# A change to a kernel

A Trainium2 kernel in raw Bass. Each change is traced through the code before it is run; then its result is given, and at the end why.

## The inputs

The reference program's inputs, by name, type and shape:

~~~text
L0_attn_x: float32 [8, 1024, 128]
L0_attn_W_in: float32 [512, 128]
L0_attn_conv_w: float32 [256, 4]
L0_attn_conv_b: float32 [256]
L0_attn_W_x: float32 [96, 256]
L0_attn_W_dt: float32 [256, 64]
L0_attn_b_dt: float32 [256]
L0_attn_A_log: float32 [256, 16]
L0_attn_Dp: float32 [256]
L0_attn_W_out: float32 [128, 256]
L0_ffn_Wqkv: float32 [384, 128]
L0_ffn_bqkv: float32 [384]
L0_ffn_Wo: float32 [128, 128]
L0_ffn_bo: float32 [128]
L0_ffn_g1: float32 [128]
L0_ffn_be1: float32 [128]
L0_ffn_g2: float32 [128]
L0_ffn_be2: float32 [128]
L0_ffn_Wg: float32 [8, 128]
L0_ffn_W1: float32 [8, 128, 512]
L0_ffn_b1: float32 [8, 512]
L0_ffn_W2: float32 [8, 512, 128]
L0_ffn_b2: float32 [8, 128]
~~~

## The kernel

This version passes the check below. Parts that the changes do not touch are left out, as marked.

~~~python
from contextlib import ExitStack
import concourse.bass as bass
from concourse import mybir
ALU = mybir.AluOpType
ACT = mybir.ActivationFunctionType
AX = mybir.AxisListType
F32 = mybir.dt.float32
BF16 = mybir.dt.bfloat16
I32 = mybir.dt.int32
P = 128
SEQS, LENGTH, D = 8, 1024, 128
DI, NST, RANK, TAPS = 256, 16, 64, 4
HEADS, HD, EXPERTS, DF = 4, 32, 8, 512
EPS = 1e-5
HALF = 512
STEPS = SEQS * LENGTH // HALF
CH = DI // P
TT = HALF // P
RING = 4
AT = {"stats": 0, "root": 0, "norm": 1, "carry_in": 1, "transpose": 2, "xnT": 2, "xcp0": 2, "xc0": 3,
      "skip": 3, "xc1": 4, "xcp1": 4, "gate": 4, "z0": 5, "tap0_0": 5, "tap0_1": 5, "z1": 6, "tap1": 6,
      "tap2": 6, "tap3": 8, "carry_out": 8, "silu": 8, "split": 9, "dbc": 10, "res": 10, "mid": 10,
# ... lines 23 to 34 stand in the diff
        cw = chan[:, 0:CH * TAPS].rearrange("p (c k) -> p c k", c=CH)
        cb, bdt, dpw = (chan[:, CH * (TAPS + i):CH * (TAPS + i + 1)] for i in range(3))
        alog = chan[:, CH * (TAPS + 3):].rearrange("p (c n) -> p c n", c=CH)
        w_x = sb("w_x", [P, CH, P])
        w_dt = sb("w_dt", [P, DI])
        aneg = sb("aneg", [P, CH, NST])
        w_out = sb("w_out", [P, CH, D])
        xin = sb("xin", [P, TT, D])
        stat = sb("stat", [P, TT, 6])
        mv = sb("mv", [P, TT, 2])
        vare = sb("vare", [P, TT])
        rstd = sb("rstd", [P, TT])
        nmean = sb("nmean", [P, TT])
        shift = sb("shift", [P, TT])
        xn = sb("xn", [P, TT, D])
        xnT = sb("xnT", [P, HALF])
        xcp = sb("xcp", [P, CH, TAPS - 1 + HALF])
# ... lines 52 to 57 stand in the diff
        xc = sb("xc", [P, 2, CH, HALF])
        zs = sb("zs", [P, 2, CH, HALF])
        delta = sb("delta", [P, 2, CH, HALF])
        u = sb("u", [P, 2, CH, HALF])
        bcs = sb("bcs", [96, 2, HALF], BF16)
        hstate = sb("hstate", [P, (STEPS + SEQS) * NST * CH])
        ccarry = sb("ccarry", [P, STEPS + SEQS, CH, TAPS - 1])
        abuf = sb("abuf", [P, RING, CH, HALF])
        bx = sb("bx", [P, 2, CH, HALF])
        hbuf = sb("hbuf", [P, RING, CH, HALF])
        crep = sb("crep", [P, RING, HALF])
        cm = sb("cm", [P, RING, CH, HALF])
        xres = sb("xres", [P, TT, D])
        yd = sb("yd", [P, CH, HALF])
        yg = sb("yg", [P, CH, HALF])
        tstat = sb("tstat", [P, TT, 6])
        tmv = sb("tmv", [P, TT, 2])
        tvare = sb("tvare", [P, TT])
        trstd = sb("trstd", [P, TT])
        tnmean = sb("tnmean", [P, TT])
# ... lines 78 to 90 left out
        s_frstd = sem("front_rstd")
        s_xn = sem("xn_normed")
        s_tp = sem("xn_transposed")
        s_xnT = sem("xnT_copied")
        s_xcp_mm = sem("xc_projected")
        s_z_mm = sem("z_projected")
        s_xcp = sem("xcp_copied")
        s_cc = sem("carry_copied")
        s_tap0 = sem("tap0_done")
        s_tap = sem("taps_done")
        s_silu = sem("silu_done")
        s_dbc = sem("dbc_projected")
        s_hi = sem("bc_hi_split")
        s_dlow = sem("dlow_copied")
        s_res = sem("bc_residual")
        s_mid = sem("bc_mid_split")
        s_bcs = sem("bc_split")
        s_dt = sem("dt_projected")
        s_sp = sem("softplus_parts")
        s_spln = sem("softplus_log")
# ... lines 111 to 119 stand in the diff
        s_cm = sem("cm_ready")
        s_y = sem("y_summed")
        s_yd = sem("yd_ready")
        s_yg = sem("yg_ready")
        s_om = sem("out_projected")
        s_tstat = sem("tail_stats")
        s_tvar = sem("tail_variance")
        s_trstd = sem("tail_rstd")
        s_on = sem("out_normed")
        s_xres = sem("xres_loaded")
        s_x1 = sem("x1_ready")
        s_x1st = sem("x1_stored")
        block = ctx.enter_context(nc.Block())
        NW = 6
        x_t = x.rearrange("(g t p) d -> g p t d", t=TT, p=P)
        x1_t = x1.rearrange("(t a g l) d -> g t a l d", t=TT, a=P // 16, g=STEPS)
        def parity(g):
            return (g if isinstance(g, int) else g.guaranteed_mod_val) % 2
        def run_steps(part, engine):
            part(0, True, False)
            with engine.Fori(0, (STEPS - 2) // 2) as pair:
                part(pair * 2 + 1, False, False)
                part(pair * 2 + 2, False, False)
            part(STEPS - 1, False, True)
        @block.sync
        def _(sp):
            for dst, src in ((w_in[:, :], w_in_t),
                             (w_x[:, :, 0:32], w_x_t[:, RANK:RANK + 32].rearrange("(c p) r -> p c r", p=P)),
                             (w_x[:, :, 64:128], w_x_t[:, 0:RANK].rearrange("(c p) r -> p c r", p=P)),
                             (w_dt[64:128, :], w_dt_t),
                             (chan[:, :], per_channel),
                             (w_out[:, :, :], w_out_t.rearrange("(c p) d -> p c d", p=P))):
                sp.dma_start(dst, src).then_inc(s_w, 16)
            def load_x(f):
                sp.dma_start(xin[:, :, :], x_t[bass.ds(f, 1)].rearrange("o p t d -> (o p) t d")).then_inc(s_xin, 16)
            def store_x1(t):
# ... lines 156 to 181 stand in the diff
        @block.tensor
        def _(pe):
            def f_transpose(f):
                pe.wait_ge(s_xn, f + 1)
                if not isinstance(f, int) or f >= 1:
                    pe.wait_ge(s_sp, 2 * f)
                for t in range(TT):
                    mm = pe.transpose(m1[:, t * P:(t + 1) * P], xn[:, t, :], ident[:, :])
                mm.then_inc(s_tp, 1)
            def f_xc(f, c):
                if c == 0:
                    pe.wait_ge(s_xnT, f + 1)
                else:
                    pe.wait_ge(s_xcp, 2 * f + 1)
                pe.matmul(m1[:, :], w_in[:, c * P:(c + 1) * P], xnT[:, :],
                          start=True, stop=True).then_inc(s_xcp_mm, 1)
            def f_z(f, c):
                if c == 0:
                    pe.wait_ge(s_xcp, 2 * f + 2)
                elif not isinstance(f, int) or f >= 1:
# ... lines 202 to 204 left out
                pe.matmul((m1, m0)[c][:, :], w_in[:, DI + c * P:DI + (c + 1) * P], xnT[:, :],
                          start=True, stop=True).then_inc(s_z_mm, 1)
            def f_dbc(f):
                pe.wait_ge(s_silu, 4 * f + 4)
                for c in range(CH):
                    mm = pe.matmul(m1[:, :], w_x[:, c, :], xc[:, parity(f), c, :], start=c == 0, stop=c == CH - 1)
                mm.then_inc(s_dbc, 1)
            def f_dt(f, c):
                pe.wait_ge(s_dlow, f + 1)
                if c == 1:
                    pe.wait_ge(s_res, f + 1)
                pe.matmul((m0, m1)[c][:, :], w_dt[64:128, c * P:(c + 1) * P], dlow[64:128, :],
                          start=True, stop=True).then_inc(s_dt, 1)
            def spread(g, n):
                k = g * NST + n
                early = isinstance(g, int) and k < 2
                if n == 0:
                    pe.wait_ge(s_bcs, g + 1)
                if not early:
# ... lines 224 to 232 stand in the diff
                    pe.wait_ge(s_yd, 2 * g)
                for c in range(CH):
                    mm = pe.matmul(ps_y[c][:, :], ident[:, :], cm[:, n % RING, c, :],
                                   start=n == 0, stop=n == NST - 1)
                mm.then_inc(s_y, 1)
            def t_project(t):
                pe.wait_ge(s_yg, t + 1)
                if isinstance(t, int) and t >= STEPS - 2:
                    pe.wait_ge(s_on, t)
                else:
                    pe.wait_ge(s_sp, 2 * t + 5)
                for j in range(TT):
                    for c in range(CH):
                        mm = pe.matmul(m0[:, j * P:(j + 1) * P], yg[:, c, j * P:(j + 1) * P], w_out[:, c, :],
                                       start=c == 0, stop=c == CH - 1)
                mm.then_inc(s_om, 1)
            def front_at(f, n):
                for at, part in (("transpose", lambda: f_transpose(f)), ("xc0", lambda: f_xc(f, 0)),
                                 ("xc1", lambda: f_xc(f, 1)), ("z0", lambda: f_z(f, 0)), ("z1", lambda: f_z(f, 1)),
# ... lines 252 to 254 left out
            def step(g, first, last):
                for n in range(NST):
                    if n < NST - 1:
                        spread(g, n + 1)
                    elif not last:
                        spread(g + 1, 0)
                    if not last:
                        front_at(g + 1, n)
                    if n >= 3:
                        sum_state(g, n - 3)
                    elif not first:
                        sum_state(g - 1, NST - 3 + n)
                    if n == AT["project"] and not first:
                        t_project(g - 1)
# ... lines 269 to 274 left out
            run_steps(step, pe)
            for n in range(NST - 3, NST):
                sum_state(STEPS - 1, n)
            t_project(STEPS - 1)
        @block.scalar
        def _(act):
            def f_norm(f):
# ... lines 282 to 287 left out
                i.then_inc(s_xn, 1)
            def t_norm(t):
                act.wait_ge(s_trstd, 2 * t + 2)
                if not isinstance(t, int) or t >= 1:
                    act.wait_ge(s_x1, t)
# ... lines 293 to 296 left out
            def f_xnT(f):
# ... lines 298 to 300 left out
                act.activation(xnT[:, :], m1[:, :], ACT.Copy).then_inc(s_xnT, 1)
            def f_xcp(f, c):
# ... lines 303 to 306 left out
                act.activation(xcp[:, c, TAPS - 1:], m1[:, :], ACT.Copy).then_inc(s_xcp, 1)
            def f_tap0(f, c):
                act.wait_ge(s_xcp, 2 * f + 1 + c)
                act.wait_ge(s_cc, 2 * f + 1)
                if not isinstance(f, int) or f >= 1:
                    act.wait_ge(s_silu, 4 * f)
                act.activation(cacc[:, c, :], xcp[:, c, 0:HALF], ACT.Identity,
                               bias=cb[:, c:c + 1], scale=cw[:, c, 0:1]).then_inc(s_tap0, 1)
            def f_silu(f):
                act.wait_ge(s_z_mm, 2 * f + 2)
                if not isinstance(f, int) or f >= 2:
                    act.wait_ge(s_yg, f - 1)
                    act.wait_ge(s_u, f - 1)
                for c in range(CH):
                    act.activation(zs[:, parity(f), c, :], (m1, m0)[c][:, :], ACT.Silu).then_inc(s_silu, 1)
                for c in range(CH):
                    act.wait_ge(s_tap, 6 * f + 5 + c)
                    act.activation(xc[:, parity(f), c, :], cacc[:, c, :], ACT.Silu).then_inc(s_silu, 1)
                act.preload_act_table_set(LN_SET)
            def f_split(f):
# ... lines 327 to 333 stand in the diff
                act.activation(dlow[64:128, :], m1[64:128, :], ACT.Copy).then_inc(s_dlow, 1)
            def f_mid(f):
                bcf = bcs[:, parity(f), :]
                act.wait_ge(s_res, f + 1)
                if not isinstance(f, int) or f >= 1:
                    act.wait_ge(s_bcs, f)
                act.activation(mid0[:, :], res1[:, :], ACT.Copy).then_inc(s_mid, 1)
                act.activation(bcf[32:64, :], res1[:, :], ACT.Copy).then_inc(s_mid, 1)
            def f_softplus(f, c):
                act.wait_ge(s_dt, 2 * f + 1 + c)
                if not isinstance(f, int) or f >= 1:
                    act.wait_ge(s_delta, f)
                act.activation(sp_abs[:, c, :], (m0, m1)[c][:, :], ACT.Abs, bias=bdt[:, c:c + 1])
                act.activation(sp_relu[:, c, :], (m0, m1)[c][:, :], ACT.Relu, bias=bdt[:, c:c + 1]).then_inc(s_sp, 1)
            def f_softlog(f):
                act.wait_ge(s_sp, 2 * f + 2)
                act.activation(sp_abs[:, :, :], sp_abs[:, :, :], ACT.Exp, scale=-1.0).then_inc(s_spln, 1)
                act.wait_ge(s_spln, 2 * f + 1)
                act.activation(sp_abs[:, :, :], sp_abs[:, :, :], ACT.Ln, bias=1.0).then_inc(s_spln, 1)
            def decay(g, n):
                k = g * NST + n
                if n == 0:
                    act.wait_ge(s_delta, g + 1)
                if not (isinstance(g, int) and k < RING):
                    act.wait_ge(s_scan, 2 * (k - RING + 1))
                for c in range(CH):
# ... lines 360 to 371 stand in the diff
                                 ("tap0_0", lambda: f_tap0(f, 0)), ("tap0_1", lambda: f_tap0(f, 1)),
                                 ("silu", lambda: f_silu(f)), ("split", lambda: f_split(f)), ("mid", lambda: f_mid(f)),
                                 ("softplus0", lambda: f_softplus(f, 0)), ("softplus1", lambda: f_softplus(f, 1)),
                                 ("softlog", lambda: f_softlog(f))):
                    if n == AT[at]:
                        part()
            def step(g, first, last):
# ... lines 379 to 388 stand in the diff
                        t_norm(g - 1)
            act.preload_act_table_set(LN_SET)
            act.wait_ge(s_w, 16 * NW)
            act.activation(aneg[:, :, :], alog, ACT.Exp).then_inc(s_aexp, 1)
            act.wait_ge(s_aexp, 1)
            act.activation(aneg[:, :, :], aneg[:, :, :], ACT.Copy, scale=-1.0).then_inc(s_aneg, 1)
            for n in range(NST):
# ... lines 396 to 402 stand in the diff
        def _(dve):
            def norm_stats(src, st, mean_var, s_bn, s_var, var_eps, less_mean, count):
                for t in range(TT):
                    i = dve.bn_stats(st[:, t, :], src(t))
                i.then_inc(s_bn, 1)
                dve.wait_ge(s_bn, 2 * count + 1)
                dve.sem_inc(carrier, 1)
                dve.wait_ge(s_consts, 1)
                for t in range(TT):
                    i = dve.bn_aggr(mean_var[:, t, :], st[:, t, :])
                i.then_inc(s_bn, 1)
                dve.wait_ge(s_bn, 2 * count + 2)
                dve.tensor_scalar(var_eps[:, :], mean_var[:, :, 1], EPS, None, ALU.add)
                dve.tensor_scalar(less_mean[:, :], mean_var[:, :, 0], -1.0, None, ALU.mult).then_inc(s_var, 1)
            def f_stats(f):
                dve.wait_ge(s_xin, 16 * (f + 1))
                norm_stats(lambda t: xin[:, t, :], stat, mv, s_fstat, s_fvar, vare, nmean, f)
            def f_carry_in(f):
                if not isinstance(f, int) or f >= 1:
                    dve.wait_ge(s_tap0, 2 * f)
                    dve.wait_ge(s_tap, 6 * f)
                dve.wait_ge(s_cc, 2 * f)
                dve.tensor_copy(xcp[:, :, 0:TAPS - 1],
                                ccarry[:, bass.ds(f, 1), :, :].rearrange("p o c k -> p (o c) k")).then_inc(s_cc, 1)
            def f_carry_out(f):
                dve.wait_ge(s_xcp, 2 * f + 2)
                dve.tensor_copy(ccarry[:, bass.ds(f + SEQS, 1), :, :].rearrange("p o c k -> p (o c) k"),
                                xcp[:, :, HALF:]).then_inc(s_cc, 1)
            def f_tap(f, k):
                for c in range(CH):
# ... lines 433 to 436 left out
                    dve.scalar_tensor_tensor(out=cacc[:, c, :], in0=xcp[:, c, k:k + HALF], scalar=cw[:, c, k:k + 1],
                                             in1=cacc[:, c, :], op0=ALU.mult, op1=ALU.add).then_inc(s_tap, 1)
            def f_res(f):
# ... lines 440 to 444 left out
                dve.tensor_tensor(res1[:, :], m1[0:32, :], bcf[0:32, :], ALU.subtract).then_inc(s_res, 1)
# ... lines 446 to 455 left out
            def make_bx(g, n):
# ... lines 457 to 459 left out
                dve.wait_ge(s_brep, k + 1)
                if not (isinstance(g, int) and k < 2):
                    dve.wait_ge(s_scan, 2 * (k - 1))
                b = ps_b[n % 2][:, :].unsqueeze(1).broadcast_to([P, CH, HALF])
                dve.tensor_tensor(bx[:, n % 2, :, :], u[:, parity(g), :, :], b, ALU.mult).then_inc(s_bx, 1)
            def scan(g, n):
# ... lines 466 to 468 left out
                if not (isinstance(g, int) and k < RING):
                    dve.wait_ge(s_cm, k - RING + 1)
                    if n % RING == 0:
                        dve.wait_ge(s_save, g * (NST // RING) + n // RING)
                for c in range(CH):
                    dve.tensor_tensor_scan(hbuf[:, n % RING, c, :], abuf[:, n % RING, c, :], bx[:, n % 2, c, :],
                                           hstate[:, bass.ds(g * (NST * CH) + n * CH + c, 1)],
                                           ALU.mult, ALU.add).then_inc(s_scan, 1)
            def save(g, n):
                dve.wait_ge(s_scan, 2 * (g * NST + n) + 2)
                dve.tensor_copy(hstate[:, bass.ds((g + SEQS) * (NST * CH) + (n + 1 - RING) * CH, RING * CH)],
                                hbuf[:, :, :, HALF - 1].rearrange("p n c -> p (n c)")).then_inc(s_save, 1)
            def t_skip(t):
# ... lines 482 to 484 left out
                for c in range(CH):
                    dve.scalar_tensor_tensor(out=yd[:, c, :], in0=xc[:, parity(t), c, :], scalar=dpw[:, c:c + 1],
                                             in1=ps_y[c][:, :], op0=ALU.mult, op1=ALU.add).then_inc(s_yd, 1)
# ... lines 488 to 497 left out
            def step(g, first, last):
                for n in range(NST):
                    make_bx(g, n)
                    if n >= 1:
                        scan(g, n - 1)
                    elif not first:
                        scan(g - 1, NST - 1)
                    if n >= 1 and n % RING == 0:
                        save(g, n - 1)
                    elif n == 0 and not first:
                        save(g - 1, NST - 1)
                    if not last:
                        front_at(g + 1, n)
                    if not first:
                        if n == AT["skip"]:
                            t_skip(g - 1)
                        if n == AT["out_stats"]:
                            t_stats(g - 1)
            dve.memset(w_x[:, :, 32:64], 0.0)
            dve.memset(hstate[:, 0:SEQS * NST * CH], 0.0)
            dve.memset(half_neg[:, :], -0.5)
            dve.memset(ccarry[:, 0:SEQS, :, :], 0.0).then_inc(s_consts, 1)
            dve.wait_ge(s_consts, 1)
            dve.wait_ge(s_w, 16 * NW)
            for n in range(NST):
                front_at(0, n)
            run_steps(step, dve)
            scan(STEPS - 1, NST - 1)
            save(STEPS - 1, NST - 1)
            t_skip(STEPS - 1)
            t_stats(STEPS - 1)
        @block.gpsimd
        def _(pool):
            def f_rstd(f):
                pool.wait_ge(s_fvar, f + 1)
                pool.tensor_tensor(rstd[:, :], vare[:, :], half_neg[:, :], ALU.pow).then_inc(s_frstd, 1)
                pool.wait_ge(s_frstd, 2 * f + 1)
                pool.tensor_tensor(shift[:, :], nmean[:, :], rstd[:, :], ALU.mult).then_inc(s_frstd, 1)
            def f_u(f):
                pool.wait_ge(s_delta, f + 1)
                if not isinstance(f, int) or f >= 2:
                    pool.wait_ge(s_bx, (f - 1) * NST)
                pool.tensor_tensor(u[:, parity(f), :, :], delta[:, parity(f), :, :], xc[:, parity(f), :, :], ALU.mult).then_inc(s_u, 1)
# ... lines 541 to 547 stand in the diff
                pool.tensor_tensor(cm[:, n % RING, :, :], hbuf[:, n % RING, :, :], c, ALU.mult).then_inc(s_cm, 1)
            def t_gate(t):
                pool.wait_ge(s_yd, 2 * t + 2)
                if not isinstance(t, int) or t >= 1:
                    pool.wait_ge(s_om, t)
                pool.tensor_tensor(yg[:, :, :], yd[:, :, :], zs[:, parity(t), :, :], ALU.mult).then_inc(s_yg, 1)
            def t_rstd(t):
                pool.wait_ge(s_tvar, t + 1)
                pool.tensor_tensor(trstd[:, :], tvare[:, :], half_neg[:, :], ALU.pow).then_inc(s_trstd, 1)
                pool.wait_ge(s_trstd, 2 * t + 1)
                pool.tensor_tensor(tshift[:, :], tnmean[:, :], trstd[:, :], ALU.mult).then_inc(s_trstd, 1)
            def t_add(t):
                pool.wait_ge(s_on, t + 1)
                pool.wait_ge(s_xres, 16 * (t + 1))
                if not isinstance(t, int) or t >= 1:
                    pool.wait_ge(s_x1st, 16 * TT * t)
                pool.tensor_tensor(x1t[:, :, :], on[:, :, :], xres[:, :, :], ALU.add).then_inc(s_x1, 1)
            def step(g, first, last):
                for n in range(NST):
                    if n >= 1:
                        product(g, n - 1)
                    elif not first:
                        product(g - 1, NST - 1)
                    if not last and n == AT["root"]:
                        f_rstd(g + 1)
                    if not first and n == AT["gate"]:
                        t_gate(g - 1)
                    if not last and n == AT["u"]:
                        f_u(g + 1)
                    if not first and n == AT["out_root"]:
                        t_rstd(g - 1)
                    if not first and n == AT["add"]:
                        t_add(g - 1)
            pool.memset(ident[:, :], 0.0).then_inc(s_sel0, 1)
            pool.wait_ge(s_sel0, 1)
            pool.affine_select(out=ident[:, :], in_=ident[:, :], compare_op=ALU.not_equal, fill=1.0, base=0,
# ... lines 584 to 586 left out
            pool.memset(sel[:, :, :], 0.0).then_inc(s_sel0, 1)
            pool.wait_ge(s_sel0, 2)
            for part in range(3):
                pool.affine_select(out=sel[:, :, :], in_=sel[:, :, :], compare_op=ALU.not_equal, fill=1.0,
# ... lines 591 to 593 left out
            pool.sem_inc(s_sel, 1)
            f_u(0)
            run_steps(step, pool)
            product(STEPS - 1, NST - 1)
            t_gate(STEPS - 1)
            t_rstd(STEPS - 1)
            t_add(STEPS - 1)
# ... lines 601 to 608 left out
def attention(nc, sem, carrier, banks, ident, half_neg, w, shared, x1, routed):
    ctx = ExitStack()
    def sb(name, shape, dt=F32):
        return ctx.enter_context(nc.sbuf_tensor(name, shape, dt))
    with ctx:
        ps_s, ps_t, ps_o, ps_ot = banks[0:2], banks[2], banks[3], banks[4]
        ps_p, ps_a, ps_l = banks[5], banks[6], banks[7]
        mask_l = sb("mask_l", [POS, P], BF16)
        mask_r = sb("mask_r", [POS, HEADS, P], BF16)
        before = sb("before", [P, P], BF16)
# ... lines 619 to 683 left out
        S = {n: sem("B_" + n) for n in names.split()}
        x1_g = x1.rearrange("(j w p) d -> j p w d", w=GT, p=P)
        def parity(j):
            return (j if isinstance(j, int) else j.guaranteed_mod_val) % 2
# ... lines 688 to 696 left out
        def run_slots(slot, engine):
            for j in range(-1, 5):
                slot(j)
            with engine.Fori(2, GROUPS // 2 - 1) as pair:
                slot(pair * 2 + 1)
                slot(pair * 2 + 2)
# ... lines 703 to 708 left out
        def _(sp):
            def load_x(j):
                if past(j, 2):
                    sp.wait_ge(S["b_normed"], j - 1)
                    sp.sem_inc(carrier, 1)
                    sp.wait_ge(S["b_stats"], 2 * (j - 1))
                    sp.sem_inc(carrier, 1)
                sp.dma_start(xg[:, parity(j), :, :], x1_g[bass.ds(j, 1)].rearrange("o p w d -> (o p) w d"))\
                  .then_inc(S[f"xg_loaded{parity(j)}"], 16)
            def load_pk(j):
                if past(j, 2):
                    sp.wait_ge(S[f"rows_scattered{parity(j)}"], 8 * GT * (j - parity(j)))
                    sp.sem_inc(carrier, 1)
                sp.dma_start(pk[:, parity(j), :, D:2 * D], x1_g[bass.ds(j, 1)].rearrange("o p w d -> (o p) w d"))\
                  .then_inc(S[f"pk_x1_loaded{parity(j)}"], 16)
            def slot(j):
                if has(j + 1):
                    load_x(j + 1)
                if has(j - 2):
                    load_pk(j - 2)
            run_slots(slot, sp)
        @block.tensor
        def _(pe):
            def b_transpose(j):
# ... lines 733 to 737 left out
                for w_ in range(GT):
                    mm = pe.transpose(ps_a[:, w_ * P:(w_ + 1) * P], xn[:, parity(j), w_, :], ident[:, :])
# ... lines 740 to 763 left out
            def turn_probs(j, i):
# ... lines 765 to 768 left out
                for h in range(HEADS):
                    mm = pe.transpose(ps_t[:, h * P:(h + 1) * P], pr[:, i % 2, h, :], ident[:, :])
# ... lines 771 to 782 left out
            def turn_o(j, i):
# ... lines 784 to 787 left out
                pe.transpose(ps_ot[:, 0:P], o[:, i % 2, :, :].rearrange("p h e -> p (h e)"), ident[:, :])\
# ... lines 789 to 795 left out
            def turn_y(j):
                pe.wait_ge(S["y_ready"], j + 1)
                pe.wait_ge(S["v_copied"], at_most(j + 4, GROUPS))
                for w_ in range(GT):
                    mm = pe.transpose(ps_a[:, w_ * P:(w_ + 1) * P], pk[:, parity(j), w_, 0:D], ident[:, :])
# ... lines 801 to 870 left out
        def _(act):
# ... lines 872 to 888 left out
            def copy_xT(j):
# ... lines 890 to 892 left out
                act.activation(xT[:, :], ps_a[:, :], ACT.Copy).then_inc(S["xT_copied"], 1)
# ... lines 894 to 914 left out
            def copy_pT(j, i):
# ... lines 916 to 919 left out
                act.activation(pT[:, i % 2, :, :], ps_t[:, :].rearrange("p (h q) -> p h q", h=HEADS), ACT.Copy)\
                   .then_inc(S["pT_copied"], 1)
            def copy_oT(j, i):
# ... lines 923 to 926 left out
                act.activation(oT[:, i % 2, :], ps_ot[:, 0:P], ACT.Copy).then_inc(S["oT_copied"], 1)
            def copy_yT(j):
# ... lines 929 to 931 left out
                act.activation(yT[:, :], ps_a[:, :], ACT.Copy).then_inc(S["yT_copied"], 1)
# ... lines 933 to 967 left out
        def _(dve):
            def stats(src, st, mean_var, s_bn, s_var, var_eps, less_mean, j):
                for t in range(GT):
                    i = dve.bn_stats(st[:, t, :], src(t))
                i.then_inc(s_bn, 1)
                dve.wait_ge(s_bn, 2 * j + 1)
                dve.sem_inc(carrier, 1)
# ... lines 975 to 1024 left out
            def choose(j):
# ... lines 1026 to 1054 left out
                dve.sem_inc(S["cum_ready"], 1)
            def place(j):
# ... lines 1057 to 1070 left out
                dve.tensor_copy(pk[:, parity(j), :, 2 * D].bitcast(I32), shared["ids"][:, bass.ds(j * GT, GT)])\
                   .then_inc(S["row_ids"], 1)
                dve.wait_ge(S["row_ids"], 5 * j + 5)
                dve.sem_inc(S["dest_ready"], 1)
# ... lines 1075 to 1149 left out
        def _(pool):
# ... lines 1151 to 1166 left out
            def root(out, var_eps, less_mean, shifted, s_var, s_out, j):
                pool.wait_ge(s_var, j + 1)
                pool.tensor_tensor(out[:, :], var_eps[:, :], half_neg[:, :], ALU.pow).then_inc(s_out, 1)
# ... lines 1170 to 1188 left out
            def scatter(j):
# ... lines 1190 to 1192 left out
                pool.sem_inc(carrier, 1)
                for t in range(GT):
                    pool.indirect_dma_start(
                        out=routed[:, :], out_offset=bass.IndirectOffsetOnAxis(ap=desti[:, parity(j), t:t + 1], axis=0),
# ... lines 1197 to 1215 left out
            for e in range(EXPERTS + 1):
                pool.indirect_dma_start(
                    out=routed[:, :], out_offset=bass.IndirectOffsetOnAxis(ap=padi[:, e:e + 1], axis=0),
# ... lines 1219 to 1222 left out
def experts(nc, sem, banks, sel, ident, half_neg, w, shared, carrier, routed, out):
    ctx = ExitStack()
    SLOTS = 4
    def sb(name, shape, dt=F32):
        return ctx.enter_context(nc.sbuf_tensor(name, shape, dt))
    with ctx:
        ps_yt, ps_h, ps_f = banks[0:2], banks[2:4], banks[4:6]
# ... lines 1230 to 1249 left out
        S = {n: sem("D_" + n) for n in names.split()}
# ... lines 1251 to 1260 left out
        def run_slots(slot, engine):
            for q in range(SLOTS):
                slot(q)
            with engine.Fori(1, QUADS // SLOTS) as turn:
# ... lines 1265 to 1275 left out
        def _(sp):
            def load(q):
                if past(q, SLOTS):
                    sp.wait_ge(S["res_ready"], 2 * (q - SLOTS + 1))
                    sp.sem_inc(carrier, 1)
                for i in range(4):
                    first = sp.value_load(shared["tile_row"][0:1, bass.ds(q * 4 + i, 1)], min_val=0,
                                          max_val=EXPERTS * CAP)
                    sp.dma_start(rows[:, fixed(q, SLOTS), i, :], routed[bass.ds(first, P), :])\
# ... lines 1285 to 1289 left out
            run_slots(slot, sp)
            for s in range(2):
                sp.wait_ge(S[f"out_scattered{s}"], 32 * QUADS)
        @block.tensor
        def _(pe):
            def turn_y(q, i):
# ... lines 1296 to 1301 left out
                pe.transpose(ps_yt[i % 2][:, 0:P], rows[:, fixed(q, SLOTS), i, 0:D], ident[:, :])\
                  .then_inc(S["y_transposed"], 1)
            def expert_of(tile):
                return pe.value_load(shared["tile_expert"][0:1, bass.ds(tile, 1)], min_val=0, max_val=EXPERTS - 1)
            def hidden(q, i):
# ... lines 1307 to 1312 left out
                one = sel[:, bass.ds(e, 1), :].rearrange("p o m -> p (o m)")
                for k in range(DF // P):
                    dst = ps_h[i % 2][:, k * P:(k + 1) * P]
                    pe.matmul(dst, bparts[:, k * P:(k + 1) * P], one, start=True, stop=False)
                    mm = pe.matmul(dst, w1[:, i % 2, k * P:(k + 1) * P], yT[:, i % 2, :], start=False, stop=True)
                mm.then_inc(S["hidden_summed"], 1)
            def outward(q, i):
# ... lines 1320 to 1323 left out
                dst = ps_f[fixed(q, 2)][:, i * D:(i + 1) * D]
                pe.matmul(dst, sel[:, bass.ds(e, 1), :].rearrange("p o m -> p (o m)"), bparts[:, DF:], start=True,
                          stop=False)
                pe.wait_ge(S["hidden_ready"], tile + 1)
                for k in range(DF // P):
                    mm = pe.matmul(dst, hT[:, i % 2, k, :],
                                   w["w2"][:, bass.ds(e, 1), k, :].rearrange("p o d -> p (o d)"),
# ... lines 1331 to 1340 left out
        def _(act):
            def copy_yT(q, i):
# ... lines 1343 to 1346 left out
                act.activation(yT[:, i % 2, :], ps_yt[i % 2][:, 0:P], ACT.Copy).then_inc(S["yT_copied"], 1)
            def copy_w1(q, i):
                tile = q * 4 + i
                e = act.value_load(shared["tile_expert"][0:1, bass.ds(tile, 1)], min_val=0, max_val=EXPERTS - 1)
                if not isinstance(q, int) or tile >= 2:
                    act.wait_ge(S["hidden_summed"], tile - 1)
                    act.sem_inc(carrier, 1)
                act.activation(w1[:, i % 2, :], w["w1"][:, bass.ds(e, 1), :].rearrange("p o f -> p (o f)"), ACT.Copy)\
# ... lines 1355 to 1370 left out
        def _(dve):
            def stats(src, n, q):
                s_bn = S[f"stats{n}"]
                for t in range(4):
                    i = dve.bn_stats(stat[n][:, t, :], src[:, t, :])
                i.then_inc(s_bn, 1)
                dve.wait_ge(s_bn, 2 * q + 1)
                dve.sem_inc(carrier, 1)
# ... lines 1379 to 1383 left out
            def norm(dst, src, n, q, done):
                dve.wait_ge(S[f"rstd{n}"], q + 1)
                for t in range(4):
                    i = dve.tensor_scalar(dst[:, t, :], src[:, t, :], mv[n][:, t, 0:1], rstd[n][:, t:t + 1],
# ... lines 1388 to 1433 left out
        def _(pool):
            def root(n, q):
                pool.wait_ge(S[f"variance{n}"], q + 1)
                pool.tensor_tensor(rstd[n][:, :], vare[n][:, :], half_neg[:, :], ALU.pow).then_inc(S[f"rstd{n}"], 1)
# ... lines 1438 to 1447 left out
            def scatter(q):
                pool.wait_ge(S["res_ready"], 2 * q + 2)
                pool.sem_inc(carrier, 1)
                for i in range(4):
                    pool.indirect_dma_start(
                        out=out[:, :],
                        out_offset=bass.IndirectOffsetOnAxis(ap=tokens[:, fixed(q, 2), i:i + 1], axis=0),
                        in_=res[:, fixed(q, 2), i, :], in_offset=None, bounds_check=SEQS * LENGTH - 1,
                        oob_is_err=False).then_inc(S[f"out_scattered{fixed(q, 2)}"], 16)
            def quad(q):
                return not isinstance(q, int) or 0 <= q < QUADS
            def slot(q):
                if quad(q - 2):
                    root(1, q - 2)
                if quad(q - 1):
                    root(0, q - 1)
                if quad(q - 2):
                    add_x1(q - 2)
                    scatter(q - 2)
            run_slots(slot, pool)
# ... lines 1468 to 1473 stand in the diff
            return ctx.enter_context(nc.sbuf_tensor(name, shape, dt))
        def sem(name):
            return ctx.enter_context(nc.semaphore(name))
        banks = [ctx.enter_context(nc.psum_tensor(f"bank{i}", [P, 512], F32)) for i in range(8)]
        sel = sb("sel", [96, 2 * NST, P], BF16)
        ident = sb("ident", [P, P])
        half_neg = sb("half_neg", [P, 4])
        w = {"wqk": sb("w_qkv", [P, 3 * D]), "bqk": sb("b_qk", [P, 2]), "wo": sb("w_o", [P, D]),
             "wg": sb("w_g", [P, EXPERTS]), "rows": sb("row_params", [P, 6, D]),
             "w1": sb("w_1", [P, EXPERTS, DF]), "w2": sb("w_2", [P, EXPERTS, DF // P, D]),
             "biases": sb("biases", [EXPERTS, DF + D]), "bias_parts": sb("bias_parts", [96, DF + D], BF16)}
        table = sb("table", [P, consts.shape[1]])
        idt = sb("idt", [P, ids.shape[1]], I32)
        at, shared = 0, {"ids": idt, "tile_row": sb("tile_row", [1, TILES], I32),
                         "tile_expert": sb("tile_expert", [1, TILES], I32)}
        for name, n in TABLE:
            shared[name] = table[:, at:at + n]
            at += n
        late = [(w["wqk"][:, :], wqkv_t), (w["bqk"][:, :], bqk), (w["wo"][:, :], wo_t), (w["wg"][:, :], wg_t),
                (w["rows"][:, :, :].rearrange("p i d -> p (i d)"), rows.partition_broadcast(P)),
                (table[:, :], consts), (idt[:, :], ids), (w["biases"][:, :], biases),
                (w["w1"][:, :, :], w1.rearrange("e p f -> p e f")),
# ... lines 1496 to 1502 stand in the diff
         ("index", TILES))
def kernel(**inputs):
    import numpy as np
    import concourse.bacc as bacc
    from concourse.bass_utils import run_bass_kernel_spmd
    a = {k: np.asarray(v) for k, v in inputs.items()}
    def lay(v):
        return np.ascontiguousarray(v)
    def blocks(name):
        return a[name].reshape(CH, P, -1).transpose(1, 0, 2).reshape(P, -1)
    p = np.arange(P)
    cols = {"order": np.tile(EXPERTS - np.arange(EXPERTS), (P, 1)),
            "region": np.tile(CAP * np.arange(EXPERTS), (P, 1)),
            "pad": p[:, None] + CAP * np.arange(EXPERTS + 1)[None, :],
            "multiples": np.tile(P * np.arange(SEQS * LENGTH // P), (P, 1)),
            "index": np.tile(np.arange(TILES), (P, 1))}
    consts = np.concatenate([cols[name] for name, _ in TABLE], 1).astype(np.float32)
    tile, half = np.divmod(np.arange(GROUPS * GT), 2)
    ids = (p[:, None] // POS) * LENGTH + p[:, None] % POS + half[None, :] * HALF + tile[None, :] * POS
    ids = np.concatenate([ids, np.full((P, 1), 1 << 20)], 1).astype(np.int32)
    arrays = {
        "x": a["L0_attn_x"].reshape(SEQS, 2, HALF, D).transpose(1, 0, 2, 3).reshape(-1, D),
        "w_in_t": a["L0_attn_W_in"].T,
        "per_channel": np.concatenate([blocks("L0_attn_" + n) for n in ("conv_w", "conv_b", "b_dt", "Dp", "A_log")], 1),
        "w_x_t": a["L0_attn_W_x"].T,
        "w_dt_t": a["L0_attn_W_dt"].T,
        "w_out_t": a["L0_attn_W_out"].T,
# ... lines 1530 to 1542 left out
    args = [nc.dram_tensor(k, v.shape, mybir.dt.from_np(v.dtype), kind="ExternalInput").ap() for k, v in arrays.items()]
    out = nc.dram_tensor("out", [SEQS * LENGTH, D], F32, kind="ExternalOutput").ap()
# ... lines 1545 to 1547 left out
~~~

## The check

Each version is built for the chip and then run in the instruction-level simulator with its race detector on. The run must end, and the outputs must be finite and agree with the reference within bounds. A version can fail by a data race, a semaphore race, a deadlock, NaN or inf, wrong values, a read of memory that it has not written, or a refusal by the build. The simulator fills memory that was never written with NaN and refuses most reads of bytes that still belong to an earlier tile. The race detector takes semaphore waits and drains, with what follows from them, as order. Queue order serves between TensorE's matmuls and transposes, except in the row-tile case below; on another engine it does not order a compute instruction's write after an earlier compute instruction's read, whatever the distance. It also counts as data races, when nothing orders them, two engines on one PSUM bank and 32-partition quadrant, reads included; two matmuls from different row tiles of one tiling mode into one bank and quadrant; and two Pool instructions in which different Q7 cores both read or both write the same 16 partitions, the cores being counted from each operand's start partition. A wait on an engine's compute instruction covers its earlier compute instructions. Most reads of SBUF or PSUM bytes last written under another tensor's name are refused, padding included.

## Change 1, to the kernel above

~~~diff
--- before.py
+++ after.py
@@ -23,12 +23,12 @@
       "dt0": 10, "softplus0": 10, "dt1": 11, "softplus1": 11, "softlog": 11, "lo": 13, "delta": 13,
       "u": 13, "project": 13, "out_stats": 14, "out_root": 14, "out_norm": 14, "add": 15}
 LN_SET = "natural_log_exp_and_others"
-def mamba(nc, sem, carrier, banks, sel, ident, half_neg, x, w_in_t, per_channel, w_x_t, w_dt_t, w_out_t, x1, late_loads, s_late):
+def mamba(nc, sem, carrier, banks, sel, ident, half_neg, x, w_in_t, per_channel, w_x_t, w_dt_t, w_out_t, x1, c_rows, late_loads, s_late):
     ctx = ExitStack()
     def sb(name, shape, dt=F32):
         return ctx.enter_context(nc.sbuf_tensor(name, shape, dt))
     with ctx:
-        ps_y, ps_b, ps_c = banks[0:2], banks[2:4], banks[4:6]
+        ps_y, ps_b = banks[0:2], banks[2:4]
         m0, m1 = banks[6:8]
         w_in = sb("w_in", [P, 2 * DI])
         chan = sb("chan", [P, CH * (TAPS + 3 + NST)])
@@ -52,6 +52,7 @@
         cacc = sb("cacc", [P, CH, HALF])
         dlow = sb("dlow", [P, HALF])
         res1 = sb("res1", [32, HALF])
+        crow = sb("crow", [32, HALF])
         mid0 = sb("mid0", [32, HALF], BF16)
         sp_abs = sb("sp_abs", [P, CH, HALF])
         sp_relu = sb("sp_relu", [P, CH, HALF])
@@ -111,9 +112,10 @@
         s_delta = sem("delta_ready")
         s_u = sem("u_ready")
         s_brep = sem("b_spread")
-        s_crep = sem("c_spread")
+        s_crow = sem("c_row_copied")
+        s_crows = sem("c_rows_stored")
+        s_crep = [sem(f"c_loaded{i}") for i in range(RING)]
         s_a = sem("decay_ready")
-        s_cs = sem("c_copied")
         s_bx = sem("bx_ready")
         s_scan = sem("scan_done")
         s_save = sem("state_saved")
@@ -156,26 +158,63 @@
                 for j in range(TT):
                     sp.dma_start(x1_t[bass.ds(t, 1), j].rearrange("o a l d -> (o a) l d"),
                                  x1t[:, j, :]).then_inc(s_x1st, 16)
-            def step(g):
-                if not isinstance(g, int) or g + 2 < STEPS:
-                    sp.wait_ge(s_xn, g + 2)
-                    load_x(g + 2)
-                if isinstance(g, int) and g == 0:
-                    for dst, src in late_loads:
-                        sp.dma_start(dst, src).then_inc(s_late, 16)
-                else:
-                    sp.wait_ge(s_x1, g)
-                    store_x1(g - 1)
-                sp.dma_start(xres[:, :, :], x_t[bass.ds(g, 1)].rearrange("o p t d -> (o p) t d")).then_inc(s_xres, 16)
+            def store_c(f):
+                sp.wait_ge(s_crow, f + 1)
+                sp.sem_inc(carrier, 1)
+                if not isinstance(f, int) or f >= 2:
+                    sp.wait_ge(s_cm, (f - 1) * NST)
+                    sp.sem_inc(carrier, 1)
+                sp.dma_start(c_rows[parity(f)], crow[NST:2 * NST, :]).then_inc(s_crows, 16)
+            def load_c(g, n):
+                k = g * NST + n
+                if n == 0:
+                    sp.wait_ge(s_crows, 16 * (g + 1))
+                    sp.sem_inc(carrier, 1)
+                if not (isinstance(g, int) and k < RING):
+                    sp.wait_ge(s_cm, k - RING + 1)
+                    sp.sem_inc(carrier, 1)
+                sp.dma_start(crep[:, n % RING, :], c_rows[parity(g), n, :].partition_broadcast(P))\
+                  .then_inc(s_crep[n % RING], 16)
+            def load_residual(t):
+                if not isinstance(t, int) or t >= 1:
+                    sp.wait_ge(s_x1, t)
+                    sp.sem_inc(carrier, 1)
+                sp.dma_start(xres[:, :, :], x_t[bass.ds(t, 1)].rearrange("o p t d -> (o p) t d")).then_inc(s_xres, 16)
+            def step(g, first, last):
+                for n in range(NST):
+                    load_c(g, n)
+                    if n == 3:
+                        if not isinstance(g, int) or g + 2 < STEPS:
+                            sp.wait_ge(s_xn, g + 2)
+                            sp.sem_inc(carrier, 1)
+                            load_x(g + 2)
+                        if first:
+                            for dst, src in late_loads:
+                                sp.dma_start(dst, src).then_inc(s_late, 16)
+                    if n == 5 and not (isinstance(g, int) and g < 2):
+                        sp.wait_ge(s_x1, g - 1)
+                        sp.sem_inc(carrier, 1)
+                        store_x1(g - 2)
+                    if n == 6 and not first:
+                        load_residual(g - 1)
+                    if n == 13 and not last:
+                        store_c(g + 1)
             load_x(0)
             sp.wait_ge(s_xn, 1)
+            sp.sem_inc(carrier, 1)
             load_x(1)
-            step(0)
-            with sp.Fori(1, STEPS - 2) as g:
-                step(g)
-            step(STEPS - 2)
-            step(STEPS - 1)
+            store_c(0)
+            step(0, True, False)
+            step(1, False, False)
+            with sp.Fori(1, (STEPS - 2) // 2) as pair:
+                step(pair * 2, False, False)
+                step(pair * 2 + 1, False, False)
+            step(STEPS - 2, False, False)
+            step(STEPS - 1, False, True)
+            load_residual(STEPS - 1)
+            store_x1(STEPS - 2)
             sp.wait_ge(s_x1, STEPS)
+            sp.sem_inc(carrier, 1)
             store_x1(STEPS - 1)
             sp.wait_ge(s_x1st, 16 * TT * STEPS)
             sp.wait_ge(s_late, 16 * len(late_loads))
@@ -224,9 +263,6 @@
                     pe.wait_ge(s_bx, k - 1)
                 rhs = bcs[:, parity(g), :]
                 pe.matmul(ps_b[n % 2][:, :], sel[:, n, :], rhs, start=True, stop=True).then_inc(s_brep, 1)
-                if not early:
-                    pe.wait_ge(s_cs, k - 1)
-                pe.matmul(ps_c[n % 2][:, :], sel[:, NST + n, :], rhs, start=True, stop=True).then_inc(s_crep, 1)
             def sum_state(g, n):
                 pe.wait_ge(s_cm, g * NST + n + 1)
                 if n == 0 and not (isinstance(g, int) and g == 0):
@@ -327,7 +363,10 @@
                 bcf = bcs[:, parity(f), :]
                 act.wait_ge(s_dbc, f + 1)
                 if not isinstance(f, int) or f >= 2:
-                    act.wait_ge(s_crep, (f - 1) * NST)
+                    act.wait_ge(s_brep, (f - 1) * NST)
+                if not isinstance(f, int) or f >= 1:
+                    act.wait_ge(s_crows, 16 * f)
+                act.activation(crow[:, :], m1[0:32, :], ACT.Copy).then_inc(s_crow, 1)
                 act.activation(bcf[0:32, :], m1[0:32, :], ACT.Copy).then_inc(s_hi, 1)
                 if not isinstance(f, int) or f >= 1:
                     act.wait_ge(s_dt, 2 * f)
@@ -360,12 +399,6 @@
                     e = act.activation(abuf[:, n % RING, c, :], delta[:, parity(g), c, :], ACT.Exp,
                                        scale=aneg[:, c, n:n + 1])
                 e.then_inc(s_a, 1)
-            def c_copy(g, n):
-                k = g * NST + n
-                act.wait_ge(s_crep, k + 1)
-                if not (isinstance(g, int) and k < RING):
-                    act.wait_ge(s_cm, k - RING + 1)
-                act.activation(crep[:, n % RING, :], ps_c[n % 2][:, :], ACT.Copy).then_inc(s_cs, 1)
             def front_at(f, n):
                 for at, part in (("norm", lambda: f_norm(f)), ("xnT", lambda: f_xnT(f)),
                                  ("xcp0", lambda: f_xcp(f, 0)), ("xcp1", lambda: f_xcp(f, 1)),
@@ -379,10 +412,8 @@
                 for n in range(NST):
                     if n < NST - 1:
                         decay(g, n + 1)
-                        c_copy(g, n + 1)
                     elif not last:
                         decay(g + 1, 0)
-                        c_copy(g + 1, 0)
                     if not last:
                         front_at(g + 1, n)
                     if n == AT["out_norm"] and not first:
@@ -396,7 +427,6 @@
                 front_at(0, n)
             act.wait_ge(s_aneg, 1)
             decay(0, 0)
-            c_copy(0, 0)
             run_steps(step, act)
             t_norm(STEPS - 1)
         @block.vector
@@ -541,7 +571,7 @@
             def product(g, n):
                 k = g * NST + n
                 pool.wait_ge(s_scan, 2 * k + 2)
-                pool.wait_ge(s_cs, k + 1)
+                pool.wait_ge(s_crep[n % RING], 16 * (g * (NST // RING) + n // RING + 1))
                 if not (isinstance(g, int) and k < RING):
                     pool.wait_ge(s_y, k - RING + 1)
                 c = crep[:, n % RING, :].unsqueeze(1).broadcast_to([P, CH, HALF])
@@ -1468,6 +1498,7 @@
 def build(nc, x, w_in_t, per_channel, w_x_t, w_dt_t, w_out_t, wqkv_t, bqk, wo_t, wg_t, rows, biases, w1, w2,
           consts, ids, out):
     x1 = nc.dram_tensor("x1_rows", [SEQS * LENGTH, D], F32, kind="Internal").ap()
+    c_rows = nc.dram_tensor("c_rows", [2, NST, HALF], F32, kind="Internal").ap()
     routed = nc.dram_tensor("routed", [EXPERTS * CAP + P, ROW], F32, kind="Internal").ap()
     with ExitStack() as ctx:
         def sb(name, shape, dt=F32):
@@ -1496,7 +1527,7 @@
                 (w["w2"][:, :, :, :], w2.rearrange("e (k p) d -> p e k d", p=P))]
         carrier = sem("waits_carried")
         s_late = sem("late_weights_loaded")
-        mamba(nc, sem, carrier, banks, sel, ident, half_neg, x, w_in_t, per_channel, w_x_t, w_dt_t, w_out_t, x1, late, s_late)
+        mamba(nc, sem, carrier, banks, sel, ident, half_neg, x, w_in_t, per_channel, w_x_t, w_dt_t, w_out_t, x1, c_rows, late, s_late)
         attention(nc, sem, carrier, banks, ident, half_neg, w, shared, x1, routed)
         experts(nc, sem, banks, sel, ident, half_neg, w, shared, carrier, routed, out)
 TABLE = (("order", EXPERTS), ("region", EXPERTS), ("pad", EXPERTS + 1), ("multiples", SEQS * LENGTH // P),
~~~

### Trace

1. The hunks, in order.
 - `mamba` takes `c_rows`; `ps_c` (banks 4 and 5) goes.
 - New SBUF tile `crow` [32, 512] F32.
 - Semaphores: `s_cs` goes; `s_crow`, `s_crows` and a list of four `s_crep` come.
 - SP program rewritten: `store_c`, `load_c`, `load_residual`, a 16-slot `step`, and moved `load_x`, `store_x1` and late loads.
 - PE `spread` loses the C matmul and its `s_cs` wait.
 - ACT `f_split` waits on `s_brep` and `s_crows` and writes `crow`; `c_copy` and its three calls go.
 - Pool `product` waits on `s_crep[n % RING]`.
 - `build` adds DRAM `c_rows` [2, 16, 512] F32 and passes it.

2. Data content. `w_x[:, :, 0:32]` loads W_x rows RANK to RANK+31, so after `f_dbc` the bank `m1` holds B in partitions 0-15 and C in 16-31. The removed matmul selected `sel[:, NST + n, :]`, which is also row 16+n. `c_rows[parity(f)]` is [16, 512] and takes `crow[NST:2 * NST, :]`, so row n is C of state n. `c_rows[parity(g), n, :].partition_broadcast(P)` is [128, 512], matching `crep[:, n % RING, :]`. The values are F32 copies, at least as exact as a bf16 split.

3. Legality. The ACT copy reads PSUM and writes SBUF with 32 partitions from 0, which is allowed. The store starts at SBUF partition 16, but it is a DMA and touches no PSUM. A broadcast source may repeat, as the Trainium skill's DMA page says; the destination names each element once. Each run is a contiguous 2 KiB row, so descriptors are few.

4. `crow`: can ACT overwrite it while a store reads? `f_split(f)` has `act.wait_ge(s_crows, 16 * f)` for f >= 1, the completion of stores 0 to f-1. The store waits `s_crow >= f + 1`. Store f cannot be issued before ACT has passed its wait, so store f cannot help meet it. For f=1 the wait is 16; for f=15 it is 240. Ordered both ways.

5. `c_rows`: store f reuses the half of f-2. It waits `s_cm >= (f - 1) * NST`: for f=2, 16, meaning products (0,0) to (0,15) ended. Each product had waited on its own load's `s_crep`, so those loads had finished reading. For f=1 the other half is untouched. Loads of g wait `s_crows >= 16 * (g + 1)` at n=0, and store g+1 is issued only at n=13 of step g, so counts cannot mix. DRAM is written before the first load.

6. `crep` slots. Load k waits `s_cm >= k - RING + 1`. For k=4 that is 1: product 0, the reader of slot 0, has ended. For k=255, it is 252: product 251. Product k waits `16 * (4g + n // 4 + 1)` on slot semaphore n % 4: k=0 gives 16, k=4 gives 32, k=255 gives 16*(60+3+1)=1024. Each semaphore receives 64 loads of 16. A slot's next load follows the product that waited for its last, so only one DMA per semaphore is in flight, as the DMA page advises. No semaphore race follows.

7. Parity and loop bounds on SP. Steps 0 and 1 are integers; `Fori(1, 7)` gives pairs 1-6, steps 2-13; then 14 and 15. `pair * 2` has residue 0 and `pair * 2 + 1` has 1, alternating with `store_c(g + 1)`. `load_x(g + 2)` runs through g=13, loading tile 15, and stops at 14. All 16 stores of C are issued (0 up front, 1-15 at n=13).

8. Does the serial SP queue deadlock? Start: `load_x(0)`, wait `s_xn` 1, `load_x(1)`, then `store_c(0)` waits for ACT's prologue `f_split(0)`, which needs only tile 0 and weights. Step 0, n=3 waits `s_xn >= 2`: ACT norm(1) at its n=1 needs `decay(0,2)` (no scan wait), Pool root(1) at n=0 and DVE stats(1), fed by `load_x(1)`; no product is needed.

9. A middle trip, g=4. At n=3, `s_xn >= 6` needs norm(5), behind `decay(4,2)`, which waits `s_scan` 126, scan k=62. Scan 62 needs `s_cm` 59, and those loads were issued in step 3. At n=13, `store_c(5)` waits `s_crow >= 6`: ACT `f_split(5)` at slot 9 needs PE `f_dbc(5)` at slot 10. PE there needs `s_bx` 74, `make_bx(4,9)`, far below loads (4,13), already issued. `f_split(5)` needs `s_crows` 80, store 4, from step 3. No cycle.

10. Tail traffic. Step g, n=5: `s_x1 >= g - 1` comes from `t_add(g - 2)` in Pool step g-1; then `store_x1(g - 2)`. n=6 loads residual g-1 after the same count. Pool `t_add(g - 1)` at slot 15 needs `s_xres` 16g and `s_x1st` 64(g-1), both issued by then. End: `load_residual(15)` waits `s_x1 >= 15`, which needs `store_x1(13)` and residual 14, both from step 15. That wait also orders `store_x1(14)`, whose data is `t_add(14)`. Then `t_add(15)` finds `s_x1st` 960 and `s_xres` 256. Ends cleanly.

11. Did a removed wait cover anything else? `s_crep` formerly covered both spreads of `bcs`; `s_brep >= (f - 1) * NST` covers every spread of f-2, the only remaining reader. Pool's `s_cs` wait covered earlier ACT reads of `trstd` and `rstd`. Pool still waits `s_scan`; the DVE scan should follow ACT's decay through `s_a`, though that wait is among left-out lines 466-468. PE's `s_cs` wait covered ACT reads of `m0` and `m1`; visible replacements are `s_sp`, `s_xnT`, `s_xcp`, `s_silu`, `s_dlow` and `s_on`. The `f_z(f,1)` wait on `m0` is left out.

12. New ACT read of `m1[0:32]`: it stands after `s_dbc` and before the `s_hi` increment. ACT is in order, and a wait on the later ACT instruction covers it. PE's next write of `m1`, `f_dt(f,1)`, waits `s_dlow` as well, issued later by ACT. No bank conflict appears.

13. Space. Printed mamba tiles with `crow` come to 149760 bytes per partition. Left-out `on`, `x1t` and `tshift`, at the shapes their uses imply, add 4112: 153872. Printed shared tiles come to 50488, and tables add about 1.5 KB. The sum is near 205900 of about 208 KiB, leaving about 7 KB. The semaphore count rises by four; the total cannot be formed.

14. Weighing. No fault was met. The riskiest access is the DMA refill of `crep` while Pool may still read the slot; `sp.wait_ge(s_cm, k - RING + 1)` closes it, and the store over `c_rows` closes by `s_cm >= (f - 1) * NST`. What remains uncertain is in left-out waits. The forecast is a pass.

Verdict before the run: it passes the check (chance of passing: 84 in 100).

### Result

The version passed the check. It also gave the right result on a Trainium2 chip.

## Why change 1 passed

A near version failed with a data race:

~~~text
PsumBankConflict: PSUM bank conflict (core 0): DVE READ(bank7) and the earlier Activation READ(bank7) both use PSUM bank 7, partitions 0-31, and nothing orders them: the earlier instruction is Activation instruction #17 and engine DVE is only synchronized with Activation instructions through #16.
Prior Instruction I-1202 : ACT Activation out=[dt.float32@crow_set:[[512, 32], [1, 512]]] in=[dt.float32@bank7_set:[[512, 32], [1, 512]], 0, 1, 0] func=ActivationFunctionType.Copy  update:S[c_row_copied]++1
[cut]
~~~

From that version to this one:

~~~diff
--- before.py
+++ after.py
@@ -365,8 +365,8 @@
                 if not isinstance(f, int) or f >= 2:
                     act.wait_ge(s_brep, (f - 1) * NST)
-                act.activation(bcf[0:32, :], m1[0:32, :], ACT.Copy).then_inc(s_hi, 1)
                 if not isinstance(f, int) or f >= 1:
                     act.wait_ge(s_crows, 16 * f)
                 act.activation(crow[:, :], m1[0:32, :], ACT.Copy).then_inc(s_crow, 1)
+                act.activation(bcf[0:32, :], m1[0:32, :], ACT.Copy).then_inc(s_hi, 1)
                 if not isinstance(f, int) or f >= 1:
                     act.wait_ge(s_dt, 2 * f)
~~~

The change gives ACT a second read of `m1[0:32, :]` in `f_split`. DVE reads the same bank 7 partitions in `f_res`: `dve.tensor_tensor(res1[:, :], m1[0:32, :], bcf[0:32, :], ALU.subtract)`. What keeps the two apart is that the `crow` copy stands before `act.activation(bcf[0:32, :], m1[0:32, :], ACT.Copy).then_inc(s_hi, 1)`. The check's rule is that a wait on an engine's compute instruction covers its earlier compute instructions, so a DVE wait met by that increment covers the `crow` read too. The waits of `f_res` are left out, but it reads the `bcf` bytes that this copy writes.

In the near version the `crow` copy followed the `s_hi` copy. Its message names the ACT copy into `crow_set` from `bank7_set`, instruction #17, and says DVE is synchronized only through #16. Instruction #16 is likely the `bcf` copy; the DVE reader is not named and is likely `f_res`. Two reads suffice: the check and the Trainium skill's PSUM page both count ACT and DVE reads of one bank and quadrant as a conflict, and that page reports wrong data on the chip. The near version on the chip: not run.

In the kernel before the change, the `bcf` copy was the only ACT read of these partitions in `f_split` and itself carried `s_hi`.

The trace in hindsight. The forecast was right. Step 12 decided it: the new read stands "before the `s_hi` increment", and a wait on the later instruction covers it. It did not name the rival DVE read in `f_res`, whose waits are left out, and step 14 ranked another access as riskiest.

Step 11 is false in "the only remaining reader": `f_res` also reads `bcf[0:32, :]`, likely the same `bcs` half. Spreads wait for `s_bcs`, so that read is likely ordered too.

The other recounted numbers hold, among them 126, 1024, 960, 149760 and 50488. Steps 11 and 13 rested partly on left-out lines; the pass settles the space total and the race doubts for the simulator. The correct chip run shows that run only.

To carry over. When a change adds an engine's read of a PSUM bank and 32-partition quadrant that another engine also reads, check that the new read stands at or before the compute instruction whose semaphore increment releases the other engine, or that other waits order the two, because two unordered reads also conflict.
